# A change to a kernel

A Trainium2 kernel in Tile for eight cores. Each change is traced through the code before it is run; then its result is given, and at the end why.

## The inputs

From the reference program:

~~~python
kernel_name = 'mk_prb_d1_jaxref_r8_a6505d'
~~~

The reference program's inputs, by name, type and shape, before any split over the cores:

~~~text
L0_attn_x: bfloat16 [2, 2048, 128]
L0_attn_Wq: bfloat16 [128, 128]
L0_attn_Wk: bfloat16 [128, 128]
L0_attn_Wv: bfloat16 [128, 128]
L0_attn_Wo: bfloat16 [128, 128]
L0_attn_Wf: bfloat16 [16, 128]
L0_attn_delta: bfloat16 [16]
L0_attn_norm_weight: bfloat16 [128]
L0_ffn_Wr: bfloat16 [8, 128]
L0_ffn_W1: bfloat16 [8, 512, 128]
L0_ffn_W2: bfloat16 [8, 128, 512]
L0_ffn_W3: bfloat16 [8, 512, 128]
~~~

## The kernel

This version passes the check below. Parts that the changes do not touch are left out, as marked.

~~~python
import numpy as np
import ml_dtypes
from concourse import mybir, bass
from concourse.replica_groups import get_cc_xor_peer_info
AF = mybir.ActivationFunctionType
ALU = mybir.AluOpType
AX = mybir.AxisListType
F32, BF, F16 = mybir.dt.float32, mybir.dt.bfloat16, mybir.dt.float16
ACT = mybir.EngineType.Activation
POOL = mybir.EngineType.Pool
ALLC = [list(range(8))]
def input_shard_spec():
    e8 = ("core_a", "core_b", "hbm")
    return {
        "L0_attn_x": ("core_a", ("core_b", "hbm"), None),
        "L0_ffn_W1": (e8, None, None),
        "L0_ffn_W2": (e8, None, None),
        "L0_ffn_W3": (e8, None, None),
    }
def _tables():
    p = np.arange(128)
    c = np.arange(128)
# ... lines 23 to 31 left out
    b["code"] = np.tile(8.0 - np.arange(1, 8), 4)[None].repeat(128, 0)
# ... lines 33 to 35 left out
        for k, v in t.items():
            off[k] = (len(tabs), o, o + v.shape[1])
            o += v.shape[1]
        tabs.append(np.concatenate([np.asarray(v, np.float32) for v in t.values()], 1).astype(ml_dtypes.bfloat16))
    g = np.zeros((8, 128, 8), np.float32)
    for r in range(8):
        for q in range(8):
            g[r, :, q] = float(q // 4 == r // 4 and q < r)
    return tabs, off, g
def _decay_table():
    j = np.arange(32)
    t = ((j[:, None, None] > j) & (j[:, None, None] <= j[:, None])).astype(np.float32)
    t[0] = np.where(j > j[:, None], -30000.0, 0.0)
    e = np.zeros((4, 32, 32, 4, 32), np.float32)
    for h in range(4):
        e[h, :, :, h] = t
    return e.reshape(128, 4096).astype(ml_dtypes.bfloat16)
ORDER = """
t6 0S 23D 15D 14D 35D 1S 2S 17O 31P 46D 20O 38D 3S 36D 16O 32P 39D 37D f4 33P 42D 34A 40D 41D 47D f3 53P 43D 4S 22D 48D 44A 49D 29O 5S 19O 93D 45A
282D 57P 6S 18O 73D 86P 55P 13O 50D 76D 25O 54A 74A 7S 88A 95P 91A 51P 77P 78D 80D 52A 56D 75P 79P 8S 9S 81P 85P 158P 61O 59P 89D 82A 10S 96D 83A 64O
97P 116D 99P 281D 28D 159D 27O 21D 11S 160D 161D 58A 90A 98P 100D 162D 67O 102D 84P 133P 60A 163D 101D 108A 62M 103A 107D 164D 26O 134D 65M 70O 110O
24D f3 165P 92A 166D 168D 173D 109O 104A 105A 167D 135P 12S 106D 30P 130P 87P 137P 170D t18 174A 63S 138A 136A 66S 114P 280D 169D 117D 171D 94D 177D
68M 172D 128P 124P 113O 176D 180D 183D 122P 142D 179P 131A 202P 191P 139D 178P 140D 186D 181P 192D 182P 184P 185P 112O 203D 188P 118P t6 115A 141O
187P 132O 193O 190D 189D 175D 123A 129A 125A 119A 126P 143P 127A 150D 147D 272P 121O 271P 144D 146D 120A 234P 230P 69S 229P t18 236A 145D 212P 276D
275D 274D 111O 151D 273D 245P 231A 223P 71M 222P 148D 72S 217P 153O 278P 277P 232D 283O 266P 247A 155D 219A 284O 214A 239P 285D 152D 225A 255P 235P
268A 246P 241A 198D 156D 211P 267P 261P 213A 149O 237D 154O 286O 287O 288O 263A 215O 224A 157O 279P 269D 289D 257A 262P 205P 248D 218P 204P 216P 250P
207A 290D 291D 251P 206A 194D 292D 226O 264D 208O 252A 256P 293P 240P 201P 233P 200P 220D 249P 300A 253D 195D 199D 258D 196D 294A 265P 295P 221P t6
296A 228P 238P 254P 301P 270P 242D 306A 209P 297A 259P 307D 298D 227P 302A 244P 308P 243P 303A 299P 312A 197O 310P 304D 315D 260P 309P 305P 210P 314D
311P 313A 318O 316D 317D 319O 320S
"""
BANKS = """
warm:0 xT:1 ws:2 tw0:2 tw1:4 tw2:1 tw3:4 xnT0:6 xnT1:7 wa0:3 wa1:3 wa2:3 wa3:1 dl:5 zn:7 vz0:1 vz1:6 ex:4 eL:3 E0:1 E1:0 E2:6 E3:2 kp:7 vp:7 qp:3 kt:6
U0:5 U1:2 U2:1 U3:4 lg:2 rk:1 xg0:7 xg1:5 sr:3 acc0:7 acc1:4 g0r:6 a0_0:2 b0_0:1 a0_1:3 b0_1:2 y1:0 a0_2:6 b0_2:6 y2:6 a1_0:1 b1_0:0 a1_1:5 b1_1:3
a1_2:1 b1_2:7 a2_0:6 b2_0:2 a2_1:7 b2_1:0 a2_2:7 b2_2:1 a3_0:2 b3_0:3 a3_1:6 b3_1:4 a3_2:4 b3_2:4 A0:4 A1:6 A2:0 A3:7 oT:5 ssq0:1 ssq1:3 yc0:0 yc1:3
"""
class _Sched:
    ENG = {"D": "DVE", "A": "ACT", "O": "POOL", "P": "PE", "S": "SP", "M": "DMA"}
    def __init__(self):
        self.ops, self.wr = [], {}
    def op(self, eng, fn, r=(), w=(), ps=(), lat=None, pri=0, tbl=None):
        eng = eng if isinstance(eng, dict) else dict([eng])
        i = len(self.ops)
        deps = set()
        for k in r:
            deps |= set(self.wr[k])
        for k in w:
            self.wr.setdefault(k, []).append(i)
        self.ops.append(dict(i=i, eng=eng, fn=fn, deps=sorted(deps), ps=tuple(ps), lat=lat, pri=pri, tbl=tbl))
        return i
    def run(self, act_set, filler, order):
        done = set()
        for word in order.split():
            if word[0] == "f":
                for _ in range(int(word[1:])):
                    filler()
            elif word[0] == "t":
                act_set(int(word[1:]))
            else:
                i, e = int(word[:-1]), self.ENG[word[-1]]
                assert i not in done and e in self.ops[i]["eng"] and done.issuperset(self.ops[i]["deps"])
                done.add(i)
                self.ops[i]["fn"](e)
        assert len(done) == len(self.ops)
def kernel(tc, ins, outs):
# ... lines 100 to 105 left out
    emd = nc.inline_tensor(_decay_table(), name="ctab_e")
    def act_set(k):
        return nc.scalar.add_instruction(mybir.InstLoadActFuncSet(
            name=nc.get_next_instruction_name(), act_func_set_id=k, engine=ACT, ins=[], outs=[]))
    with (
        tc.sbuf_pool(name="wrk", bufs=1) as wp,
        tc.psum_pool(name="mm", bufs=1) as pm,
        tc.manual_schedule(),
    ):
        sc_ = _Sched()
        op = sc_.op
        ENG = {"DVE": nc.vector, "ACT": nc.scalar, "POOL": nc.gpsimd, "PE": nc.tensor, "SP": nc.sync}
        pst = {}
        bank = dict(w.split(":") for w in BANKS.split())
        def ps(name, shape=(128, 512), dt=F32):
            if name not in pst:
                pst[name] = pm.tile(list(shape), dt, name="mmt", tag="mm" + bank[name])
            return pst[name]
        def sb(name, shape, dt=BF):
            return wp.tile(list(shape), dt, name=name)
        def V(n, k=1.0):
            return ("DVE", 69 + n * 1.042 * k)
        def cp(e, o, i):
            (nc.scalar.copy if e == "ACT" else ENG[e].tensor_copy)(o, i)
        def evac(n):
            return {"ACT": 52 + n * 0.833, "DVE": 65 + n * 1.042}
        def mmc(n, cnt=1):
            return ("PE", cnt * max(n / 1.95 + 3, 27))
        xm = sb("xm", [128, 4, 128])
# ... lines 135 to 142 left out
        st = {}
        def load(name, dst, src, t):
            nload.append(name)
            op(("SP", 1), lambda e: nc.sync.dma_start(out=dst, in_=src), w=[name], lat=t, pri=10 ** 8 - 10 ** 6 * len(nload))
# ... lines 147 to 159 left out
        def ldgate(e):
            pid = st["pid"] = nc.sync.partition_id()
            nc.sync.dma_start(out=gate[:], in_=gtd[bass.ds(pid, 1)].rearrange("o p r -> (o p) r"))
        op(("SP", 20), ldgate, w=["gate"], lat=9000, pri=10 ** 6)
        def C(k):
            t, a, b = off[k]
            return ctb[:, a:b]
        op(("POOL", 390), lambda e: None, w=["pool0"], pri=10 ** 7)
        ident = sb("ident", [128, 128])
        ones = sb("ones", [128, 128])
# ... lines 170 to 177 left out
        def ms(name, t, v, d, eng="DVE", pri=5000):
            op((eng, d), lambda e: ENG[e].memset(t, v), w=[name], pri=pri)
# ... lines 180 to 195 left out
        id16 = sb("id16", [128, 128], F16)
        op(("POOL", 230), lambda e: nc.gpsimd.tensor_copy(id16[:], ident[:]), r=["ident"], w=["id16"])
        for k in range(3):
            op(("PE", 263), lambda e, k=k: nc.tensor.matmul(ps("warm")[:], lhsT=zrow[:, 0:128], rhs=zrow[:], start=True, stop=True), r=["zrow"], w=[f"warm{k}"], ps=["warm"], pri=10 ** 6 - k)
        xT = sb("xT", [128, 4, 128])
        op(("PE", 264), lambda e: [nc.tensor.transpose(ps("xT", (128, 4, 128), BF)[:, c], xm[:, c], ident[:]) for c in range(4)], r=["xm", "ident"], w=["xTp"], ps=["xT"])
        op(evac(512), lambda e: cp(e, xT[:], ps("xT")[:]), r=["xTp"], w=["xT"], ps=["xT"])
        st6 = sb("st6", [128, 4, 6], F32)
        mv = sb("mv", [128, 4, 2], F32)
        for c in range(4):
            op(("DVE", 202), lambda e, c=c: nc.vector.bn_stats(st6[:, c], xm[:, c]), r=["xm"], w=[f"st{c}"])
        for c in range(4):
            op(("DVE", 75), lambda e, c=c: nc.vector.bn_aggr(mv[:, c], st6[:, c]), r=[f"st{c}"], w=["mv"])
        rstd = sb("rstd", [128, 4], F32)
        rs1 = sb("rs1", [128, 4], F32)
        rs2 = sb("rs2", [128, 4], F32)
        op(("DVE", 70), lambda e: nc.vector.tensor_scalar(rs1[:], mv[:, :, 1], 1e-5, None, op0=ALU.add), r=["mv"], w=["rs1"])
        op(("ACT", 97), lambda e: nc.scalar.activation(rs2[:], rs1[:], AF.Ln), r=["rs1"], w=["rs2"], tbl=6)
        op(("ACT", 97), lambda e: nc.scalar.activation(rstd[:], rs2[:], AF.Exp, scale=-0.5), r=["rs2"], w=["rstd"], tbl=6)
        wm1, wm2 = sb("wm1", [8, 1], F32), sb("wm2", [8, 1], F32)
        wrc, whi, wlo = sb("wrc", [8, 128], F32), sb("whi", [8, 128]), sb("wlo", [8, 128])
        op(V(128), lambda e: nc.vector.tensor_reduce(wm1[:], wr[:], axis=AX.X, op=ALU.add), r=["wr"], w=["wm1"])
        op(V(1), lambda e: nc.vector.tensor_scalar(wm2[:], wm1[:], 1.0 / 128.0, None, op0=ALU.mult), r=["wm1"], w=["wm2"])
        op(V(128), lambda e: nc.vector.tensor_scalar(wrc[:], wr[:], wm2[:], None, op0=ALU.subtract), r=["wm2"], w=["wrc"])
# ... lines 220 to 223 left out
        def t_ws(e):
            t = ps("ws", (128, 32), BF)
            nc.tensor.transpose(t[:, 0:16], wf[:], ident[0:16, 0:16])
            nc.tensor.transpose(t[:, 16:24], whi[:], ident[0:8, 0:8])
            nc.tensor.transpose(t[:, 24:32], wlo[:], ident[0:8, 0:8])
        op(("PE", 200), t_ws, r=["wf", "whi", "wlo", "ident"], w=["wsp"], ps=["ws"])
        op(evac(32), lambda e: cp(e, wsT[:], ps("ws")[:]), r=["wsp"], w=["wsT"], ps=["ws"])
        wown = sb("wown", [128, 4, 384])
        wall = sb("wall", [128, 4, 8, 384])
        def t_w(f):
            def go(e):
                t = ps(f"tw{f}", (128, 3, 128), BF)
                nc.tensor.transpose(t[:, 0], w1n[:, f], ident[:])
                nc.tensor.transpose(t[:, 1], w3n[:, f], ident[:])
                nc.tensor.transpose(t[:, 2], w2n[:].rearrange("d (p f) -> d f p", f=4)[:, f], ident[:])
            return go
        for f in range(4):
            op(("PE", 198), t_w(f), r=["w1n", "w3n", "w2n", "ident"], w=[f"tw{f}"], ps=[f"tw{f}"], pri=8000 if f == 0 else 0)
            op({"ACT": 371, "DVE": 265}, lambda e, f=f: cp(e, wown[:, f].rearrange("p (k c) -> p k c", k=3), ps(f"tw{f}")[:]), r=[f"tw{f}"], w=[f"wown{f}"], ps=[f"tw{f}"], pri=8000 if f == 0 else 0)
        colw = tc.collective(replica_groups=ALLC, shared_outs=[wall[:]], sems=4)
        def bcw(f):
            def go(e):
                if f == 0:
                    st["cw"] = colw.__enter__()
                cc = st["cw"]
                inc = cc.remote_dma_broadcast_einops(wall[:, f], wown[:, f], remote_sem=cc.sems[f], repeat="R p c -> S p R c")
                cc.wait_inc(cc.sems[f], inc, acquire=[wall[:, f]])
                if f == 3:
                    colw.__exit__(None, None, None)
            return go
        for f in range(4):
            op(("POOL", 80), bcw(f), r=[f"wown{f}"] + ([f"bc{f-1}"] if f else []), w=[f"bc{f}"], lat=0, pri=10 ** 5 - f)
            op(("DMA", 2220), lambda e: None, r=[f"bc{f}"] + ([f"wd{f-1}"] if f else ["emd"]), w=[f"wd{f}"], lat=0)
            op(("SP", 1), lambda e: None, r=[f"wd{f}"], w=[f"wall{f}"], lat=900 if f == 0 else 400)
        xn = sb("xn", [128, 4, 128])
        nbias = sb("nbias", [128, 4], F32)
        op(V(4), lambda e: nc.vector.scalar_tensor_tensor(nbias[:], mv[:, :, 0], -1.0, rstd[:], op0=ALU.mult, op1=ALU.mult), r=["mv", "rstd"], w=["nbias"])
        xnT = sb("xnT", [128, 512])
        for c in range(4):
            op({"DVE": 223, "ACT": 387}, lambda e, c=c: nc.scalar.activation(xn[:, c], xm[:, c], AF.Identity, scale=rstd[:, c:c + 1], bias=nbias[:, c:c + 1]) if e == "ACT" else
               nc.vector.tensor_scalar(xn[:, c], xm[:, c], mv[:, c, 0:1], rstd[:, c:c + 1], op0=ALU.subtract, op1=ALU.mult), r=["mv", "rstd", "xm", "nbias"], w=[f"xn{c}"])
            op(("PE", 66), lambda e, c=c: nc.tensor.transpose(ps(f"xnT{c//2}", (128, 2, 128), BF)[:, c % 2], xn[:, c], ident[:]), r=[f"xn{c}"], w=[f"xnTp{c//2}"], ps=[f"xnT{c//2}"])
        for k in range(2):
            op(evac(256), lambda e, k=k: cp(e, xnT[:].rearrange("d (p c) -> d c p", c=4)[:, 2 * k:2 * k + 2], ps(f"xnT{k}")[:]), r=[f"xnTp{k}"], w=["xnT"], ps=[f"xnT{k}"])
        xns = ["xn0", "xn1", "xn2", "xn3"]
        waT = sb("waT", [128, 3, 128])
# ... lines 270 to 272 left out
        for k in range(4):
            op(("PE", 66), lambda e, k=k: nc.tensor.transpose(ps(f"wa{k}", (128, 128), BF)[:], wa[:, k], ident[:]), r=[f"wa{k}", "ident"], w=[f"waTp{k}"], ps=[f"wa{k}"])
        op(evac(128), lambda e: cp(e, wvf[:, :, 0:32].rearrange("d h (r v) -> d h r v", r=4), ps("wa2")[:].rearrange("d (r h v) -> d h r v", r=4, h=4)), r=["waTp2"], w=["wvf"], ps=["wa2"])
        op(evac(16), lambda e: cp(e, wvf[:, :, 32:36], wfT.rearrange("d (r h) -> d h r", r=4)), r=["wsT"], w=["wvf"])
        for k in (1, 2, 0):
            op(evac(128), lambda e, k=k: cp(e, waT[:, k], ps(f"wa{k}")[:]), r=[f"waTp{k}"], w=[f"waT{k}"], ps=[f"wa{k}"])
        op(V(1), lambda e: nc.vector.tensor_copy(nwf[:], nw[:]), r=["nw"], w=["nwf"])
        op(V(128), lambda e: nc.vector.tensor_scalar(woT[:], ps("wa3")[:], nwf[:], None, op0=ALU.mult), r=["waTp3", "nwf"], w=["woT"], ps=["wa3"])
        dl = sb("dl", [128, 20], F32)
        def t_dl(e):
            t = ps("dl", (128, 20))
            nc.tensor.matmul(t[:, 0:16], lhsT=ones[0:1, :], rhs=drow[:], start=True, stop=True, skip_group_check=True)
            for h in range(4):
                nc.tensor.matmul(t[32 * h:32 * h + 32, 16:20], lhsT=ones[0:1, 0:32], rhs=drow[:].rearrange("o (r h) -> o h r", h=4)[:, h],
                                 start=True, stop=True, skip_group_check=True)
        op(("PE", 130), t_dl, r=["ones", "drow"], w=["dlp"], ps=["dl"])
        op(V(20), lambda e: nc.vector.tensor_copy(dl[:], ps("dl")[:]), r=["dlp"], w=["dl"], ps=["dl"])
        op(("PE", 120), lambda e: [nc.tensor.matmul(ps("zn", (128, 4, 16))[:, c], lhsT=xnT[:, 128 * c:128 * c + 128], rhs=wfT, start=True, stop=True) for c in range(4)],
           r=["xnT", "wsT"], w=["znp"], ps=["zn"])
        for k in range(2):
            op(("PE", 190), lambda e, k=k: [nc.tensor.matmul(ps(f"vz{k}", (128, 8, 36))[32 * h:32 * h + 32, s], lhsT=xnT[:, 256 * k + 32 * s:256 * k + 32 * s + 32], rhs=wvf[:, h], start=True, stop=True, skip_group_check=True)
                                                for s in range(8) for h in range(4)], r=["xnT", "wvf"], w=[f"vzp{k}"], ps=[f"vz{k}"])
        z = sb("z", [128, 128], F32)
        op(V(64), lambda e: nc.vector.tensor_tensor(z[:, 64:128].rearrange("p (c h) -> p c h", c=4), ps("zn")[:], dl[:, 0:16].unsqueeze(1).to_broadcast([128, 4, 16]), op=ALU.add), r=["znp", "dl"], w=["z"], ps=["zn"])
        for k in range(2):
            op(V(32), lambda e, k=k: nc.vector.tensor_tensor(z[:, 32 * k:32 * k + 32].rearrange("p (s r) -> p s r", r=4), ps(f"vz{k}")[:, :, 32:36], dl[:, 16:20].unsqueeze(1).to_broadcast([128, 8, 4]), op=ALU.add), r=[f"vzp{k}", "dl"], w=["z"], ps=[f"vz{k}"])
        la, lb, lc = sb("la", [128, 128], F32), sb("lb", [128, 128], F32), sb("lc", [128, 128], F32)
        op(("ACT", 200), lambda e: nc.scalar.activation(la[:], z[:], AF.Abs), r=["z"], w=["la"])
# ... lines 301 to 311 left out
        op(mmc(64), lambda e: nc.tensor.matmul(ps("ex", (128, 64))[:], lhsT=C("SU"), rhs=lf[:, 64:128], start=True, stop=True), r=["lf", "ctb"], w=["exp"], ps=["ex"])
        ex = sb("ex", [128, 64])
# ... lines 314 to 317 left out
        op(("DVE", 140), lambda e: nc.vector.tensor_scalar(lfE[:], lf[:, 0:64], bm6[:, 4:5], bm6[:, 5:6], op0=ALU.mult, op1=ALU.add), r=["lf", "bm6"], w=["lfE"])
        eL = sb("eL", [128, 512])
        a16 = sb("a16", [128, 16], F32)
        op(mmc(128, 4), lambda e: [nc.tensor.matmul(ps("eL")[:, 128 * c:128 * c + 128], lhsT=lf8[:, c], rhs=C("TRI"), start=True, stop=True) for c in range(4)], r=["lf8", "ctb"], w=["eLp"], ps=["eL"])
# ... lines 322 to 324 left out
        E = sb("E", [128, 32, 64])
# ... lines 326 to 330 left out
        op(mmc(128, 4), lambda e: [nc.tensor.matmul(ps("kp", (128, 4, 128))[:, c], lhsT=xnT[:, 128 * c:128 * c + 128], rhs=waT[:, 1], start=True, stop=True) for c in range(4)], r=["xnT", "waT1"], w=["kp"], ps=["kp"])
# ... lines 332 to 335 left out
        op(mmc(128, 4), lambda e: [nc.tensor.matmul(ps("vp", (128, 4, 128))[:, c], lhsT=xnT[:, 128 * c:128 * c + 128], rhs=waT[:, 2], start=True, stop=True) for c in range(4)], r=["xnT", "waT2"], w=["vp"], ps=["vp"])
        op(evac(512), lambda e: cp(e, vn[:], ps("vp")[:]), r=["vp"], w=["vn"], ps=["vp"])
        qT = sb("qT", [128, 512])
        op(mmc(512), lambda e: nc.tensor.matmul(ps("qp")[:], lhsT=waT[:, 0], rhs=xnT[:], start=True, stop=True), r=["xnT", "waT0"], w=["qp"], ps=["qp"])
        op(("ACT", 478), lambda e: nc.scalar.activation(qT[:], ps("qp")[:], AF.Silu), r=["qp"], w=["qT"], ps=["qp"], tbl=18)
        kT = sb("kT", [128, 512])
        op(mmc(512), lambda e: nc.tensor.matmul(ps("kt")[:], lhsT=waT[:, 1], rhs=xnT[:], start=True, stop=True), r=["xnT", "waT1"], w=["ktp"], ps=["kt"])
# ... lines 343 to 347 left out
        op(("PE", 200), lambda e: [nc.tensor.matmul(ps(f"U{u}", (128, 32, 4))[32 * r:32 * r + 32, :, c], lhsT=kd[32 * u:32 * u + 32, c, 32 * r:32 * r + 32], rhs=vn[32 * u:32 * u + 32, c, 32 * r:32 * r + 32],
                                                     start=True, stop=True, skip_group_check=True) for c in range(4) for k in range(4) for r in range(4) for u in ((r + k) % 4,)],
           r=["kd", "vn"], w=["Up"], ps=["U0", "U1", "U2", "U3"])
        U = sb("U", [128, 32, 4, 4], F32)
        for u in range(4):
            op(evac(128), lambda e, u=u: cp(e, U[:, :, :, u], ps(f"U{u}")[:]), r=["Up"], w=["U"], ps=[f"U{u}"])
        S = sb("S", [128, 32, 16])
        op(("DVE", 1116), lambda e: nc.vector.tensor_tensor_scan(S[:].rearrange("p v s -> p (v s)"), ab[:].rearrange("p v s -> p (v s)"), U[:].rearrange("p v c u -> p (v c u)"), 0.0, op0=ALU.mult, op1=ALU.add), r=["U", "ab"], w=["S"])
# ... lines 356 to 361 left out
        op(V(32), lambda e: nc.vector.tensor_copy(snd[:], S[:, :, 15]), r=["S"], w=["snd"])
        sts, sta = sb("sts", [128, 8, 32]), sb("sta", [128, 8], F32)
        cols = tc.collective(replica_groups=ALLC, shared_outs=[sta[:], sts[:]], sems=2)
        def bca(e):
            cc = st["cs"] = cols.__enter__()
            inc = cc.remote_dma_broadcast_einops(sta[:].unsqueeze(2), snda[:], remote_sem=cc.sems[0], repeat="R p c -> S p R c")
            cc.wait_inc(cc.sems[0], inc, acquire=[sta[:]])
        op(("POOL", 750), bca, r=["snda", "bc3", "wall3"], w=["bca"], lat=600, pri=10 ** 5)
        def bcs(e):
            cc = st["cs"]
            inc = cc.remote_dma_broadcast_einops(sts[:], snd[:], remote_sem=cc.sems[1], repeat="R p c -> S p R c")
            cc.wait_inc(cc.sems[1], inc, acquire=[sts[:]])
            cols.__exit__(None, None, None)
# ... lines 375 to 380 left out
        def mmlg(e):
            t = ps("lg", (128, 4, 8))
            for c in range(4):
                nc.tensor.matmul(t[:, c], lhsT=xT[:, c], rhs=wsT[:, 16:24], start=True, stop=False)
                nc.tensor.matmul(t[:, c], lhsT=xT[:, c], rhs=wsT[:, 24:32], start=False, stop=True)
        op(mmc(8, 8), mmlg, r=["xT", "wsT"], w=["lgp"], ps=["lg"])
        lg, lm = sb("lg", [128, 4, 8], F32), sb("lm", [128, 4], F32)
        oh0, oh1 = sb("oh0", [128, 4, 7], F32), sb("oh1", [128, 4, 7], F32)
        em = sb("em", [128, 4], F32)
        oh = ohp[:, 21:49].rearrange("p (c e) -> p c e", c=4)
        code = C("code").rearrange("p (c e) -> p c e", c=4)
        def b7(t):
            return t[:].unsqueeze(2).to_broadcast([128, 4, 7])
        op(V(32), lambda e: nc.vector.tensor_tensor(lg[:], ps("lg")[:], rstd[:].unsqueeze(2).to_broadcast([128, 4, 8]), op=ALU.mult), r=["lgp", "rstd"], w=["lg"], ps=["lg"])
        op(V(28), lambda e: nc.vector.tensor_reduce(lm[:], lg[:, :, 1:8], axis=AX.X, op=ALU.max), r=["lg"], w=["lm"])
        op(V(28), lambda e: nc.vector.tensor_tensor(oh0[:], lg[:, :, 1:8], b7(lm), op=ALU.is_equal), r=["lm", "lg"], w=["oh0"])
        op(V(28), lambda e: nc.vector.tensor_tensor(oh1[:], oh0[:], code, op=ALU.mult), r=["oh0", "ctb"], w=["oh1"])
        op(V(28), lambda e: nc.vector.tensor_reduce(em[:], oh1[:], axis=AX.X, op=ALU.max), r=["oh1"], w=["em"])
        op(V(28), lambda e: nc.vector.tensor_tensor(oh, code, b7(em), op=ALU.is_equal), r=["em", "ohp0"], w=["oh"])
        def mmrk(e):
            t = ps("rk", (128, 28))
            nc.tensor.matmul(t[:], lhsT=C("triS"), rhs=ohp[:, 21:49], start=True, stop=False)
            for k in range(1, 4):
                nc.tensor.matmul(t[:], lhsT=ones[:], rhs=ohp[:, 21 - 7 * k:49 - 7 * k], start=False, stop=(k == 3))
        op(mmc(28, 4), mmrk, r=["oh", "ohp0", "ones", "ctb"], w=["rkp"], ps=["rk"])
        rk28, rk = sb("rk28", [128, 4, 7], F32), sb("rk", [128, 4], F32)
        s1, s2, bad, slot = (sb(n, [128, 4], F32) for n in ("s1", "s2", "bad", "slot"))
        slh = sb("slh", [128, 4], F16)
        op(V(28), lambda e: nc.vector.tensor_tensor(rk28[:], ps("rk")[:].rearrange("p (c e) -> p c e", c=4), oh, op=ALU.mult), r=["rkp", "oh"], w=["rk28"], ps=["rk"])
        op(V(28), lambda e: nc.vector.tensor_reduce(rk[:], rk28[:], axis=AX.X, op=ALU.add), r=["rk28"], w=["rk"])
        op(V(4), lambda e: nc.vector.tensor_scalar(s1[:], em[:], -128.0, 896.0, op0=ALU.mult, op1=ALU.add), r=["em"], w=["s1"])
        op(V(4), lambda e: nc.vector.tensor_scalar(bad[:], rk[:], 127.5, 4096.0, op0=ALU.is_gt, op1=ALU.mult), r=["rk"], w=["bad"])
        op(V(4), lambda e: nc.vector.tensor_tensor(s2[:], s1[:], rk[:], op=ALU.add), r=["rk", "s1"], w=["s2"])
        op(V(4), lambda e: nc.vector.tensor_tensor(slot[:], s2[:], bad[:], op=ALU.add), r=["s2", "bad"], w=["slot"])
        op(V(4), lambda e: nc.vector.tensor_tensor(slh[:], s2[:], bad[:], op=ALU.add), r=["s2", "bad"], w=["slh"])
        gd, gth, gr = (sb(n, [128, 4], F32) for n in ("gd", "gth", "gr"))
        g0 = sb("g0", [128, 4], F16)
        op(V(4), lambda e: nc.vector.tensor_tensor(gd[:], lg[:, :, 0], lm[:], op=ALU.subtract), r=["lg", "lm"], w=["gd"])
        op(("ACT", 97), lambda e: nc.scalar.activation(gth[:], gd[:], AF.Tanh, scale=0.5), r=["gd"], w=["gth"], tbl=18)
        op(V(4), lambda e: nc.vector.tensor_scalar(gr[:], gth[:], -0.5, 0.5, op0=ALU.mult, op1=ALU.add), r=["gth"], w=["gr"])
        op(V(4), lambda e: nc.vector.tensor_scalar(g0[:], gth[:], 0.5, 0.5, op0=ALU.mult, op1=ALU.add), r=["gth"], w=["g0"])
        G = sb("G", [128, 4, 896])
        xg = sb("xg", [128, 896])
        for c in range(4):
            op(("DVE", 363), lambda e, c=c: nc.vector.tensor_scalar(G[:, c], iot[:], slot[:, c:c + 1], None, op0=ALU.is_equal), r=["slot", "iot"], w=[f"G{c}"])
            for k in range(2):
                op(mmc(448), lambda e, c=c, k=k: nc.tensor.matmul(ps(f"xg{k}", (128, 448))[:], lhsT=xn[:, c], rhs=G[:, c, 448 * k:448 * k + 448], start=(c == 0), stop=(c == 3)),
                   r=[f"xn{c}", f"G{c}"] + ([f"xgp{k}"] if c else []), w=[f"xgp{k}"], ps=[f"xg{k}"])
        for k in range(2):
            op(evac(448), lambda e, k=k: cp(e, xg[:, 448 * k:448 * k + 448], ps(f"xg{k}")[:]), r=[f"xgp{k}"], w=["xg"], ps=[f"xg{k}"])
        def mmsr(e):
            t = ps("sr")
            for c in range(4):
                nc.tensor.matmul(t[:, 128 * c:128 * c + 128], lhsT=slh[:, c:c + 1].to_broadcast([128, 128]), rhs=id16[:], start=(c == 0), stop=True, skip_group_check=True)
        op(mmc(128, 4), mmsr, r=["slh", "id16"], w=["srp"], ps=["sr"])
        srow = sb("srow", [128, 512], F16)
        op({"ACT": 613, "DVE": 602}, lambda e: nc.scalar.activation(srow[:], ps("sr")[:], AF.Identity, bias=negp[:]) if e == "ACT" else
           nc.vector.tensor_scalar(srow[:], ps("sr")[:], negp[:], None, op0=ALU.add), r=["srp", "negp"], w=["srow"], ps=["sr"])
        GT = sb("GT", [128, 7, 512])
        for e_ in range(7):
            op({"DVE": 202, "POOL": 1452}, lambda e, k=e_: ENG[e].tensor_scalar(GT[:, k], srow[:], 128.0 * k, None, op0=ALU.is_equal), r=["srow"], w=[f"GT{e_ // 4}"])
        def w1(f, e):
            return wall[:, f, e, 0:128]
        def w3(f, e):
            return wall[:, f, e, 128:256]
        def w2(f, e):
            return wall[:, f, e, 256:384]
        G0P = False
        OFF = ((0, 1), (0, 0), (1, 0))
        def acc(k):
            return ps(f"acc{k}", (128, 2, 128))
        for k in range(2):
            op(mmc(128, 2), lambda e, k=k: [nc.tensor.matmul(acc(k)[:, c], lhsT=ident[:], rhs=xm[:, 2 * k + c], start=(c == 0), stop=False, skip_group_check=True) for c in range(2)], r=["xm", "ident"], w=[f"acc0{k}"], ps=[f"acc{k}"])
        op(mmc(128, 4), lambda e: [nc.tensor.matmul(ps("g0r", (128, 4, 128))[:, c], lhsT=g0[:, c:c + 1].to_broadcast([128, 128]), rhs=id16[:], start=(c == 0), stop=True, skip_group_check=True) for c in range(4)],
           r=["g0", "id16"], w=["g0r"], ps=["g0r"])
        xn0 = sb("xn0", [128, 512])
        if G0P:
            g0s = sb("g0s", [128, 512], F16)
            op(evac(512), lambda e: cp(e, g0s[:].rearrange("p (q c) -> p c q", c=4), ps("g0r")[:]), r=["g0r"], w=["g0s"], ps=["g0r"])
            op({"POOL": 1138, "DVE": 332}, lambda e: ENG[e].tensor_tensor(xn0[:], xnT[:], g0s[:], op=ALU.mult), r=["g0s", "xnT"], w=["xn0"])
        else:
            op(V(512), lambda e: nc.vector.tensor_tensor(xn0[:].rearrange("p (q c) -> p c q", c=4), xnT[:].rearrange("p (q c) -> p c q", c=4), ps("g0r")[:], op=ALU.mult), r=["g0r", "xnT"], w=["xn0"], ps=["g0r"])
        ES = ((0,), (1, 2, 3, 4), (5, 6, 7))
        def ffn(f, g):
            es = ES[g]
            n = 512 if g == 0 else 128 * len(es)
            nm = f"{f}_{g}"
            s_, h_ = sb("sl" + nm, [128, n]), sb("hh" + nm, [128, n])
            xin, xib = (["xnT"], ["xn0"]) if g == 0 else (["xg"], ["xg"])
            def up(which, wfn):
                def go(e):
                    t = ps(which + nm, (128, n))
                    if g == 0:
                        nc.tensor.matmul(t[:], lhsT=wfn(f, 0), rhs=(xnT if which == "a" else xn0)[:], start=True, stop=True)
                    else:
                        for j, ex_ in enumerate(es):
                            nc.tensor.matmul(t[:, 128 * j:128 * j + 128], lhsT=wfn(f, ex_), rhs=xg[:, 128 * ex_ - 128:128 * ex_], start=True, stop=True, skip_group_check=True)
                return go
            d = mmc(512) if g == 0 else mmc(128, len(es))
            op(d, up("a", w1), r=xin + [f"wall{f}"], w=["a" + nm], ps=["a" + nm])
            op(d, up("b", w3), r=xib + [f"wall{f}"], w=["b" + nm], ps=["b" + nm])
            op(("ACT", 52 + 0.833 * n), lambda e: nc.scalar.activation(s_[:], ps("a" + nm)[:], AF.Silu), r=["a" + nm], w=["sl" + nm], ps=["a" + nm], tbl=18)
            if (f, g) in OFF:
                b_ = sb("bb" + nm, [128, n])
                op(evac(n), lambda e: cp(e, b_[:], ps("b" + nm)[:]), r=["b" + nm], w=["bb" + nm], ps=["b" + nm])
                op(("POOL", 32 + 2.16 * n), lambda e: nc.gpsimd.tensor_tensor(h_[:], b_[:], s_[:], op=ALU.mult), r=["bb" + nm, "sl" + nm], w=["hh" + nm])
            else:
                op(V(n), lambda e: nc.vector.tensor_tensor(h_[:], ps("b" + nm)[:], s_[:], op=ALU.mult), r=["b" + nm, "sl" + nm], w=["hh" + nm], ps=["b" + nm])
            def down(js):
                def go(e):
                    for j in js:
                        if g:
                            nc.tensor.matmul(ps(f"y{g}", (128, 4, 128))[:, j], lhsT=h_[:, 128 * j:128 * j + 128], rhs=w2(f, es[j]), start=(f == 0 and j == 0), stop=(f == 3), skip_group_check=True)
                        else:
                            nc.tensor.matmul(acc(j // 2)[:, j % 2], lhsT=h_[:].rearrange("p (q c) -> p c q", c=4)[:, j], rhs=w2(f, 0), start=False, stop=(f == 3), skip_group_check=True)
                return go
            if g:
                op(mmc(128, n // 128), down(range(n // 128)), r=["hh" + nm] + ([f"y{g}_{f-1}"] if f else []), w=[f"y{g}_{f}"], ps=[f"y{g}"])
            else:
                for k in range(2):
                    op(mmc(128, 2), down((2 * k, 2 * k + 1)), r=["hh" + nm, f"acc0{k}"], w=[f"acc{k}"], ps=[f"acc{k}"])
        for f in range(4):
            for g in range(3):
                ffn(f, g)
        Pm = [sb(f"P{r}", [128, 512]) for r in range(4)]
        for k in range(2):
            op(("PE", 405), lambda e, k=k: [nc.tensor.matmul(ps(f"A{r}")[:, 32 * s:32 * s + 32], lhsT=kx[32 * r:32 * r + 32, s].rearrange("p h i -> p (h i)"), rhs=qT[32 * r:32 * r + 32, 32 * s:32 * s + 32],
                                                             start=True, stop=True, skip_group_check=True) for s in range(16) for r in (2 * k, 2 * k + 1)], r=["kx", "qT"], w=[f"A{2*k}", f"A{2*k+1}"], ps=[f"A{2*k}", f"A{2*k+1}"])
        for r in range(4):
            op(V(512), lambda e, r=r: nc.vector.tensor_tensor(Pm[r][:].rearrange("p (s i) -> p s i", i=32), ps(f"A{r}")[:].rearrange("p (s i) -> p s i", i=32), Ev[:, r], op=ALU.mult), r=[f"A{r}", "E"], w=[f"P{r}"], ps=[f"A{r}"])
        def oT():
            return ps("oT")
        for k in range(2):
            op(("PE", 405), lambda e, k=k: [nc.tensor.matmul(oT()[32 * r:32 * r + 32, 32 * s:32 * s + 32], lhsT=vb[:, s, r].rearrange("p h d -> p (h d)"), rhs=Pm[r][:, 32 * s:32 * s + 32],
                                                             start=(s == 0), stop=False, skip_group_check=True) for s in range(16) for r in (2 * k, 2 * k + 1)], r=[f"P{2*k}", f"P{2*k+1}", "vb"], w=[f"oTz{k}", "oTa"], ps=["oT"])
        op(("PE", 890), lambda e: [nc.tensor.matmul(oT()[32 * r:32 * r + 32, 32 * s:32 * s + 32], lhsT=Sm[32 * r:32 * r + 32, :, s - 1], rhs=qt[32 * r:32 * r + 32, s], start=False, stop=False, skip_group_check=True) for s in range(1, 16) for r in range(4)],
           r=["Sm", "qt", "oTz0", "oTz1"], w=["oTa"], ps=["oT"])
        gm, sf = sb("gm", [128, 8], F32), [sb(f"sf{k}", [128, 16], F32) for k in range(3)]
        for k in range(3):
            ms(f"sf{k}i", sf[k][:], 1.0, 24)
        op({"DVE": 77, "POOL": 195}, lambda e: ENG[e].tensor_scalar(gm[:], sta[:], 1.0, None, op0=ALU.subtract), r=["bca"], w=["gm"])
        op({"DVE": 77, "POOL": 162}, lambda e: ENG[e].tensor_tensor(gm[:], gm[:], gate[:], op=ALU.mult), r=["gm", "gate"], w=["gm2"])
        op({"DVE": 77, "POOL": 195}, lambda e: ENG[e].tensor_scalar(sf[0][:, 0:8], gm[:], 1.0, None, op0=ALU.add), r=["gm2", "sf0i"], w=["sf0"])
        for k in range(2):
            op({"DVE": 77, "POOL": 162}, lambda e, k=k: ENG[e].tensor_tensor(sf[k + 1][:, 0:8], sf[k][:, 0:8], sf[k][:, 1 << k:8 + (1 << k)], op=ALU.mult), r=[f"sf{k}", f"sf{k + 1}i"], w=[f"sf{k + 1}"])
        cf = sb("cf", [128, 8], F32)
        op({"DVE": 77, "POOL": 162}, lambda e: ENG[e].tensor_tensor(cf[:], sf[2][:, 1:9], sf[2][:, 5:13], op=ALU.mult), r=["sf2"], w=["cf0"])
        op({"DVE": 77, "POOL": 162}, lambda e: ENG[e].tensor_tensor(cf[:], cf[:], gate[:], op=ALU.mult), r=["cf0", "gate"], w=["cf"])
        sg, sc = sb("sg", [128, 32, 8], F32), sb("sc", [128, 32], F32)
        Sd = sb("Sd", [128, 128])
        op({"POOL": 798, "DVE": 340}, lambda e: ENG[e].tensor_tensor(sg[:], sts[:].rearrange("p r v -> p v r"), cf[:].unsqueeze(1).to_broadcast([128, 32, 8]), op=ALU.mult), r=["bcs", "cf"], w=["sg"])
        op(V(256), lambda e: nc.vector.tensor_reduce(sc[:], sg[:], axis=AX.X, op=ALU.add), r=["sg"], w=["sc"])
        op({"DVE": 202, "POOL": 442}, lambda e: ENG[e].tensor_tensor(Sd[:].rearrange("p (r v) -> p r v", r=4), sc[:].unsqueeze(1).to_broadcast([128, 4, 32]),
                                                           C("BD").rearrange("p (r v) -> p r v", r=4), op=ALU.mult), r=["sc", "ctb"], w=["Sd"])
        op(mmc(512), lambda e: nc.tensor.matmul(oT()[:], lhsT=Sd[:], rhs=qc[:].rearrange("p s i -> p (s i)"), start=False, stop=True, skip_group_check=True), r=["Sd", "qc", "oTa"], w=["oT"], ps=["oT"])
        ob, o2 = sb("ob", [128, 512]), sb("o2", [128, 512])
        r2, rr = sb("r2", [128, 2, 256], F32), sb("rr", [128, 2, 256], F32)
        def hv(t, k):
            return t.rearrange("p (q c) -> p q c", c=4)[:, :, 2 * k:2 * k + 2]
        def h2(t, k):
            return t[:, k].rearrange("p (q c) -> p q c", c=2)
        for k in range(2):
            op(("ACT", 265), lambda e, k=k: nc.scalar.activation(hv(o2[:], k), hv(oT()[:], k), AF.Square), r=["oT"], w=[f"o2{k}"], ps=["oT"])
            op(mmc(256), lambda e, k=k: nc.tensor.matmul(ps(f"ssq{k}", (128, 256))[:].rearrange("p (q c) -> p q c", c=2), lhsT=ones[:], rhs=hv(o2[:], k), start=True, stop=True), r=[f"o2{k}", "ones"], w=[f"ssq{k}"], ps=[f"ssq{k}"])
            op(("ACT", 400), lambda e, k=k: nc.scalar.activation(r2[:, k], ps(f"ssq{k}")[:], AF.Ln, scale=1.0 / 128.0, bias=epsb[:]), r=[f"ssq{k}", "epsb"], w=[f"r2{k}"], ps=[f"ssq{k}"], tbl=6)
            op(("ACT", 265), lambda e, k=k: nc.scalar.activation(rr[:, k], r2[:, k], AF.Exp, scale=-0.5), r=[f"r2{k}"], w=[f"rr{k}"], tbl=6)
            op(V(256), lambda e, k=k: nc.vector.tensor_tensor(hv(ob[:], k), hv(oT()[:], k), h2(rr, k), op=ALU.mult), r=["oT", f"rr{k}"], w=[f"ob{k}"], ps=["oT"])
            op(mmc(128, 2), lambda e, k=k: [nc.tensor.matmul(acc(k)[:, c], lhsT=ob[:].rearrange("p (q c) -> p c q", c=4)[:, 2 * k + c], rhs=woT[:], start=False, stop=True, skip_group_check=True) for c in range(2)],
               r=[f"ob{k}", "woT", f"acc0{k}"], w=[f"acc{k}"], ps=[f"acc{k}"])
        res = sb("res", [128, 512])
        ys = sb("ys", [128, 7, 128])
        op(evac(512), lambda e: cp(e, ys[:, 0:4], ps("y1")[:]), r=["y1_3"], w=["ys0"], ps=["y1"])
        op(evac(384), lambda e: cp(e, ys[:, 4:7], ps("y2")[:, 0:3]), r=["y2_3"], w=["ys1"], ps=["y2"])
        for k, es in enumerate(((0, 1, 2, 3), (4, 5, 6))):
            for hf in range(2):
                op(mmc(128, 2 * len(es)), lambda e, es=es, hf=hf: [nc.tensor.matmul(ps(f"yc{hf}", (128, 2, 128))[:, c], lhsT=GT[:, ee, 256 * hf + 128 * c:256 * hf + 128 * c + 128], rhs=ys[:, ee], start=(ee == 0 and c == 0), stop=(ee == 6), skip_group_check=True)
                                                 for c in range(2) for ee in es], r=[f"GT{k}", f"ys{k}"] + ([f"yc0{hf}"] if k else []), w=[f"yc{k}{hf}"], ps=[f"yc{hf}"])
        as_ = sb("as_", [128, 4, 128], F32)
        for k in range(2):
            op(evac(256), lambda e, k=k: cp(e, as_[:, 2 * k:2 * k + 2], acc(k)[:]), r=[f"acc{k}"], w=[f"as{k}"], ps=[f"acc{k}"])
        for c in range(4):
            op(("DVE", 263), lambda e, c=c: nc.vector.scalar_tensor_tensor(res[:, 128 * c:128 * c + 128], ps(f"yc{c // 2}")[:, c % 2], gr[:, c:c + 1], as_[:, c], op0=ALU.mult, op1=ALU.add), r=[f"yc0{c // 2}", f"yc1{c // 2}", "gr", f"as{c // 2}"], w=[f"res{c // 2}"], ps=[f"yc{c // 2}"])
        every = sb("every", [128, 8, 512])
        colo = tc.collective(replica_groups=ALLC, shared_outs=[every[:]], sems=2)
        def gather(k):
            def go(e):
                if k == 0:
                    st["co"] = colo.__enter__()
                cc = st["co"]
                for arm in tc.SwitchCoreId([POOL]):
                    rank = arm.logical % 8
                    if rank:
                        peer = get_cc_xor_peer_info(arm.logical, rank, node_id_4=arm.node_id_4)
                        cc.remote_dma(every[:, rank, 256 * k:256 * k + 256], res[:, 256 * k:256 * k + 256], remote_sem=cc.sems[k], pid=peer.peer_pid,
                                      routing_id=peer.peer_routing_id, dma_engine_mask=peer.peer_dma_mask)
                    else:
                        inc = sum(bin(get_cc_xor_peer_info(arm.logical + r, r, node_id_4=arm.node_id_4).peer_dma_mask).count("1") for r in range(1, 8))
                        cc.wait_entry_barrier(synchronizes=[every[:]])
                        cc.wait_inc(cc.sems[k], inc, acquire=[every[:, 1:8, 256 * k:256 * k + 256]])
                if k == 1:
                    colo.__exit__(None, None, None)
            return go
        for k in range(2):
            op(("POOL", 300), gather(k), r=[f"res{k}", "bcs"] + (["every0"] if k else []), w=[f"every{k}"], lat=2000)
        ov = out[:, :, :].rearrange("b (q p c) d -> p (b q) (c d)", q=4, c=4)
        def store(e):
            with tc.If(st["pid"] == 0):
                for k in range(2):
                    nc.sync.dma_start(out=ov[:, 0, 256 * k:256 * k + 256], in_=res[:, 256 * k:256 * k + 256])
                for k in range(2):
                    nc.sync.dma_start(out=ov[:, 1:8, 256 * k:256 * k + 256], in_=every[:, 1:8, 256 * k:256 * k + 256])
        op(("SP", 2000), store, r=["res0", "res1", "every0", "every1"])
        sc_.run(act_set, lambda: nc.tensor.matmul(ps("warm")[:, 0:256], lhsT=zrow[:, 0:128], rhs=zrow[:, 0:256], start=True, stop=True), ORDER)
~~~

## The check

Each version is built for the chip and then run in the instruction-level simulator with its race detector on. The run must end, and the outputs must be finite and agree with the reference within bounds. A version can fail by a data race, a semaphore race, a deadlock, NaN or inf, wrong values, a read of memory that it has not written, or a refusal by the build. The simulator fills memory that was never written with NaN and refuses most reads of bytes that still belong to an earlier tile. Tile gives a tile its slot at its first write; tiles of one tag take their slots in the order in which the code first writes them, while other ready work may be reordered; a deadlock over slots is found when the kernel is built.

## Change 1, to the kernel above

~~~diff
--- before.py
+++ after.py
@@ -51,23 +51,25 @@
         e[h, :, :, h] = t
     return e.reshape(128, 4096).astype(ml_dtypes.bfloat16)
 ORDER = """
-t6 0S 23D 15D 14D 35D 1S 2S 17O 31P 46D 20O 38D 3S 36D 16O 32P 39D 37D f4 33P 42D 34A 40D 41D 47D f3 53P 43D 4S 22D 48D 44A 49D 29O 5S 19O 93D 45A
-282D 57P 6S 18O 73D 86P 55P 13O 50D 76D 25O 54A 74A 7S 88A 95P 91A 51P 77P 78D 80D 52A 56D 75P 79P 8S 9S 81P 85P 158P 61O 59P 89D 82A 10S 96D 83A 64O
-97P 116D 99P 281D 28D 159D 27O 21D 11S 160D 161D 58A 90A 98P 100D 162D 67O 102D 84P 133P 60A 163D 101D 108A 62M 103A 107D 164D 26O 134D 65M 70O 110O
-24D f3 165P 92A 166D 168D 173D 109O 104A 105A 167D 135P 12S 106D 30P 130P 87P 137P 170D t18 174A 63S 138A 136A 66S 114P 280D 169D 117D 171D 94D 177D
-68M 172D 128P 124P 113O 176D 180D 183D 122P 142D 179P 131A 202P 191P 139D 178P 140D 186D 181P 192D 182P 184P 185P 112O 203D 188P 118P t6 115A 141O
-187P 132O 193O 190D 189D 175D 123A 129A 125A 119A 126P 143P 127A 150D 147D 272P 121O 271P 144D 146D 120A 234P 230P 69S 229P t18 236A 145D 212P 276D
-275D 274D 111O 151D 273D 245P 231A 223P 71M 222P 148D 72S 217P 153O 278P 277P 232D 283O 266P 247A 155D 219A 284O 214A 239P 285D 152D 225A 255P 235P
-268A 246P 241A 198D 156D 211P 267P 261P 213A 149O 237D 154O 286O 287O 288O 263A 215O 224A 157O 279P 269D 289D 257A 262P 205P 248D 218P 204P 216P 250P
-207A 290D 291D 251P 206A 194D 292D 226O 264D 208O 252A 256P 293P 240P 201P 233P 200P 220D 249P 300A 253D 195D 199D 258D 196D 294A 265P 295P 221P t6
-296A 228P 238P 254P 301P 270P 242D 306A 209P 297A 259P 307D 298D 227P 302A 244P 308P 243P 303A 299P 312A 197O 310P 304D 315D 260P 309P 305P 210P 314D
-311P 313A 318O 316D 317D 319O 320S
+t6 0S 14D 1S 2S 3S 4S 5S 6S 7S 8S 9S 10S 11S 12S 21D 15D 16O 17O 32P 18O 29O 19O 36D f5 33P 20O 38D 37D 31P 26O 35D 34A 40D 30P 41D 42D 39D 46D 53P
+43D 25O 47D 44A 22D 59P 48D 45A 54A 55P 73D 49D 78A 86P 50D 95P 76D 80A 51P 74D 77P 96D 88A 79P 61O 23D 56D 75P 27O 52A 81P 91A 85P 93D 158P 82D 83A
+64O 57P 89A 84P 90A 159D 97P 99P 58A 160D 116D 161D 98P 100D 60A 130P 162D 102D 101D 92A 163D 87P 108D 137P 103A 164D 62M 104A 168D 173D 165P 107D
+304P 105A 133P 166D 94D 112O 167D 106D 278D 169D 170D 113O f3 114P 135P 305D 171D 279D 117D 177D 124P 67O t18 174A 109O 138A 134D 178P 65M 63S 136A
+111O 118P 139D 179P 131A 180D 142O 128P 172D 183D 182P 191P 28D 176D 186D 181P 184P 280D 140D 187P 68M 66S 24D 175D 13O 192D 185P t6 115A 119A 129A
+200P 70O 132O 188P 189D 120A 126P 122P 201D 190A 121O 125A 150D 143P 155D 194O 71M 69S 203P 127A 141D 145D 221P 123A 146D 269P 151D 144D 306D 205A
+147D 270P 156D 197O 272D 223A 209P 220P 273D 227P 72S 237P 274D 307P 153O 148D t18 229A 260P 110O 222A 210P 228P 281O 211A 259P 271D 149O 243P 212A
+202P 282D 193D 253P 261A 199D 276P 308D 283D 309A 152D 284D 245A 275P 230D 154O 157O 277P 204A 285D 286D 239A 287D 262D 213O 248P 255A 232P 288D 238P
+250A 215P 289D 244P 217A 240D 264P 290O 216P 234A 254P 206O 246D 214P 266A 291P 256D 249P 231P 298A 247P 224O 292A 218D 207P 299P 265P 251D 233P 208P
+267D 242P 196O 263P 235D 293P t6 300A 225P 257P 219P 294A 195D 236P 312D 252P 301A 241P 295A 268P 198D 310P 314P 296D 313A 302D 297P 316P 318D 303P
+226P 258P 320D 311P 321D 315P 319D 324O 317P 323D 322D 325O 326S
 """
 BANKS = """
-warm:0 xT:1 ws:2 tw0:2 tw1:4 tw2:1 tw3:4 xnT0:6 xnT1:7 wa0:3 wa1:3 wa2:3 wa3:1 dl:5 zn:7 vz0:1 vz1:6 ex:4 eL:3 E0:1 E1:0 E2:6 E3:2 kp:7 vp:7 qp:3 kt:6
-U0:5 U1:2 U2:1 U3:4 lg:2 rk:1 xg0:7 xg1:5 sr:3 acc0:7 acc1:4 g0r:6 a0_0:2 b0_0:1 a0_1:3 b0_1:2 y1:0 a0_2:6 b0_2:6 y2:6 a1_0:1 b1_0:0 a1_1:5 b1_1:3
-a1_2:1 b1_2:7 a2_0:6 b2_0:2 a2_1:7 b2_1:0 a2_2:7 b2_2:1 a3_0:2 b3_0:3 a3_1:6 b3_1:4 a3_2:4 b3_2:4 A0:4 A1:6 A2:0 A3:7 oT:5 ssq0:1 ssq1:3 yc0:0 yc1:3
+warm:0 xT:1 ws:2 tw0:2 tw1:3 tw2:4 tw3:1 xnT0:6 xnT1:7 wa0:3 wa1:5 wa2:4 wa3:4 dl:5 zn:6 vz0:5 vz1:7 ex:4 eL:1 E0:7 E1:6 E2:0 E3:7 kp:2 vp:3 qp:7 kt:1
+U0:1 U1:5 U2:4 U3:3 lg:2 rk:7 xg0:5 xg1:3 sr:0 g0r:2 a0_0:1 b0_0:2 acc0:4 acc1:6 a0_1:1 b0_1:7 y1:5 a0_2:5 b0_2:3 y2:1 a1_0:2 b1_0:6 a1_1:6 b1_1:6
+a1_2:0 b1_2:3 a2_0:0 b2_0:6 a2_1:2 b2_1:2 a2_2:1 b2_2:0 a3_0:5 b3_0:4 a3_1:4 b3_1:3 a3_2:1 b3_2:1 A0:5 A1:0 A2:7 A3:4 oT:7 ssq0:0 ssq1:2 cnt:6 ov0:7
+ov1:3 yc0:5 yc1:4
 """
+OVT = 6
 class _Sched:
     ENG = {"D": "DVE", "A": "ACT", "O": "POOL", "P": "PE", "S": "SP", "M": "DMA"}
     def __init__(self):
@@ -240,6 +242,8 @@
         for f in range(4):
             op(("PE", 198), t_w(f), r=["w1n", "w3n", "w2n", "ident"], w=[f"tw{f}"], ps=[f"tw{f}"], pri=8000 if f == 0 else 0)
             op({"ACT": 371, "DVE": 265}, lambda e, f=f: cp(e, wown[:, f].rearrange("p (k c) -> p k c", k=3), ps(f"tw{f}")[:]), r=[f"tw{f}"], w=[f"wown{f}"], ps=[f"tw{f}"], pri=8000 if f == 0 else 0)
+        CAP = 128
+        PE_, DVE_ = mybir.EngineType.PE, mybir.EngineType.DVE
         colw = tc.collective(replica_groups=ALLC, shared_outs=[wall[:]], sems=4)
         def bcw(f):
             def go(e):
@@ -449,8 +453,6 @@
         OFF = ((0, 1), (0, 0), (1, 0))
         def acc(k):
             return ps(f"acc{k}", (128, 2, 128))
-        for k in range(2):
-            op(mmc(128, 2), lambda e, k=k: [nc.tensor.matmul(acc(k)[:, c], lhsT=ident[:], rhs=xm[:, 2 * k + c], start=(c == 0), stop=False, skip_group_check=True) for c in range(2)], r=["xm", "ident"], w=[f"acc0{k}"], ps=[f"acc{k}"])
         op(mmc(128, 4), lambda e: [nc.tensor.matmul(ps("g0r", (128, 4, 128))[:, c], lhsT=g0[:, c:c + 1].to_broadcast([128, 128]), rhs=id16[:], start=(c == 0), stop=True, skip_group_check=True) for c in range(4)],
            r=["g0", "id16"], w=["g0r"], ps=["g0r"])
         xn0 = sb("xn0", [128, 512])
@@ -492,13 +494,13 @@
                         if g:
                             nc.tensor.matmul(ps(f"y{g}", (128, 4, 128))[:, j], lhsT=h_[:, 128 * j:128 * j + 128], rhs=w2(f, es[j]), start=(f == 0 and j == 0), stop=(f == 3), skip_group_check=True)
                         else:
-                            nc.tensor.matmul(acc(j // 2)[:, j % 2], lhsT=h_[:].rearrange("p (q c) -> p c q", c=4)[:, j], rhs=w2(f, 0), start=False, stop=(f == 3), skip_group_check=True)
+                            nc.tensor.matmul(acc(j // 2)[:, j % 2], lhsT=h_[:].rearrange("p (q c) -> p c q", c=4)[:, j], rhs=w2(f, 0), start=(f == 0 and j % 2 == 0), stop=False, skip_group_check=True)
                 return go
             if g:
                 op(mmc(128, n // 128), down(range(n // 128)), r=["hh" + nm] + ([f"y{g}_{f-1}"] if f else []), w=[f"y{g}_{f}"], ps=[f"y{g}"])
             else:
                 for k in range(2):
-                    op(mmc(128, 2), down((2 * k, 2 * k + 1)), r=["hh" + nm, f"acc0{k}"], w=[f"acc{k}"], ps=[f"acc{k}"])
+                    op(mmc(128, 2), down((2 * k, 2 * k + 1)), r=["hh" + nm] + ([f"acc0{k}"] if f else []), w=[f"acc{k}"] + ([] if f else [f"acc0{k}"]), ps=[f"acc{k}"])
         for f in range(4):
             for g in range(3):
                 ffn(f, g)
@@ -547,6 +549,43 @@
             op(V(256), lambda e, k=k: nc.vector.tensor_tensor(hv(ob[:], k), hv(oT()[:], k), h2(rr, k), op=ALU.mult), r=["oT", f"rr{k}"], w=[f"ob{k}"], ps=["oT"])
             op(mmc(128, 2), lambda e, k=k: [nc.tensor.matmul(acc(k)[:, c], lhsT=ob[:].rearrange("p (q c) -> p c q", c=4)[:, 2 * k + c], rhs=woT[:], start=False, stop=True, skip_group_check=True) for c in range(2)],
                r=[f"ob{k}", "woT", f"acc0{k}"], w=[f"acc{k}"], ps=[f"acc{k}"])
+        cnt, cnti = sb("cnt", [128, 7], F32), sb("cnti", [128, 1], mybir.dt.int32)
+        op(mmc(7, 4), lambda e: [nc.tensor.matmul(ps("cnt", (128, 7))[:], lhsT=ones[:], rhs=oh[:, c], start=(c == 0), stop=(c == 3)) for c in range(4)], r=["oh", "ones"], w=["cntp"], ps=["cnt"])
+        op(V(7), lambda e: nc.vector.tensor_copy(cnt[:], ps("cnt")[:]), r=["cntp"], w=["cnt"], ps=["cnt"])
+        op(V(7), lambda e: nc.vector.tensor_reduce(cnti[:], cnt[:], axis=AX.X, op=ALU.max), r=["cnt"], w=["cnti"])
+        def overflow(e):
+            big = nc.values_load(cnti[0:1, 0:1], engines=[PE_, ACT, DVE_], min_val=0, max_val=512)
+            late, lx, dg, mx = sb("late", [128, 4], F32), sb("lx", [128, 4], F32), sb("dg", [128, 4, 128]), sb("mx", [128, 512])
+            xx, hv_, yv, xb = sb("xx", [128, 512]), sb("hv_", [128, 512]), sb("yv", [128, 512]), sb("xb", [128, 4, 128])
+            with tc.If(big > CAP):
+                act_set(18)
+                nc.vector.tensor_scalar(late[:], rk[:], CAP - 0.5, None, op0=ALU.is_gt)
+                nc.vector.tensor_tensor(late[:], late[:], gr[:], op=ALU.mult)
+                for x_ in range(1, 8):
+                    nc.vector.tensor_scalar(lx[:], em[:], float(x_), None, op0=ALU.is_equal)
+                    nc.vector.tensor_tensor(lx[:], lx[:], late[:], op=ALU.mult)
+                    for c in range(4):
+                        nc.vector.tensor_scalar(dg[:, c], ident[:], lx[:, c:c + 1], None, op0=ALU.mult)
+                    nc.tensor.matmul(ps("ov0")[:], lhsT=ones[:], rhs=dg[:].rearrange("k c p -> k (c p)"), start=True, stop=True)
+                    nc.vector.tensor_tensor(xx[:].rearrange("d (p c) -> d c p", c=4), xnT[:].rearrange("d (p c) -> d c p", c=4), ps("ov0", (128, 4, 128))[:], op=ALU.mult)
+                    for f in range(4):
+                        nc.tensor.matmul(ps("ov0")[:], lhsT=w1(f, x_), rhs=xnT[:], start=True, stop=True)
+                        nc.scalar.activation(hv_[:], ps("ov0")[:], AF.Silu)
+                        nc.tensor.matmul(ps("ov0")[:], lhsT=w3(f, x_), rhs=xx[:], start=True, stop=True)
+                        nc.vector.tensor_tensor(hv_[:], ps("ov0")[:], hv_[:], op=ALU.mult)
+                        nc.tensor.matmul(ps("ov1")[:], lhsT=w2(f, x_), rhs=hv_[:], start=(x_ == 1 and f == 0), stop=(x_ == 7 and f == 3))
+                nc.vector.tensor_copy(yv[:], ps("ov1")[:])
+                for c in range(4):
+                    nc.tensor.transpose(ps("ov0", (128, 4, 128), BF)[:, c], yv[:].rearrange("d (p c) -> d c p", c=4)[:, c], ident[:])
+                nc.vector.tensor_tensor(xb[:], ps("ov0", (128, 4, 128), BF)[:], xm[:], op=ALU.add)
+                nc.vector.tensor_copy(xm[:], xb[:])
+                if OVT != 18:
+                    act_set(OVT)
+        op(("PE", 700), overflow, r=["cnti", "gr", "em", "rk", "xm", "xnT", "ones", "rstd", "ident"] + [f"xn{c}" for c in range(4)] + [f"xTp"] + [f"st{c}" for c in range(4)] + [f"wall{f}" for f in range(4)], w=["ovf"], ps=["ov0", "ov1"])
+        op(("DVE", 210), lambda e: None, r=["cnti"], w=["ovfd"])
+        op(("ACT", 220), lambda e: None, r=["cnti"], w=["ovfa"])
+        for k in range(2):
+            op(mmc(128, 2), lambda e, k=k: [nc.tensor.matmul(acc(k)[:, c], lhsT=ident[:], rhs=xm[:, 2 * k + c], start=False, stop=True, skip_group_check=True) for c in range(2)], r=["ovf", "ident", f"acc0{k}"], w=[f"acc{k}"], ps=[f"acc{k}"])
         res = sb("res", [128, 512])
         ys = sb("ys", [128, 7, 128])
         op(evac(512), lambda e: cp(e, ys[:, 0:4], ps("y1")[:]), r=["y1_3"], w=["ys0"], ps=["y1"])
~~~

### Trace

1. Hunks in order.
- `ORDER` is replaced and now ends at `326S`. `BANKS` is replaced, with new names `cnt:6 ov0:7 ov1:3`. `OVT = 6` is added.
- `CAP = 128`, `PE_` and `DVE_` are added near the `wall` collective.
- The two ops that seeded `acc{k}` with `xm` through `ident` are removed.
- The `down` matmuls of group 0 take `start=(f == 0 and j % 2 == 0), stop=False`. The f = 0 op now writes `acc0{k}`, and later ones read it.
- New `cnt`, `cnti`, an `overflow` op (PSUM `ov0`, `ov1`; SBUF `late, lx, dg, mx, xx, hv_, yv, xb`), two empty ops, and two matmul ops that add `xm` into `acc{k}`.

2. Does the op count fit `ORDER`? The old list ran to 320, so it held 321 ops. Two go and eight come: `cntp`, `cnt`, `cnti`, `overflow`, `ovfd`, `ovfa` and two `acc` matmul ops. That gives 327 ops, 0 to 326. Counting back from store = 326: gathers 324-325, `res` 320-323, `as_` 318-319, `yc` 314-317, `ys` 312-313, `xm` adds 310-311, empties 308-309, overflow 307, `cnti` 306, `cnt` 305, `cntp` 304. The letters `304P 305D 306D 307P 308D 309A 310P` match the engines, and 304, 305, 306, 307 stand in that order. The numbering agrees.

3. Is `acc` still started correctly without the seed? For f = 0, j = 0 the matmul into `acc(0)[:, 0]` has `start=True`. It clears the bank's written-bits. j = 1 writes `[:, 1]` with `start=False` onto clear bits and overwrites, as the Trainium skill's PSUM page describes. j = 2 and j = 3 do the same for `acc(1)`. At f = 1 the op reads `acc0{k}`, so it comes later and accumulates; f = 3 does likewise. The `ob` matmuls and the new `xm` matmuls name `acc0{k}` in `r`, so neither can precede the start. All are on TensorE, whose matmuls complete in program order. The group holds the FFN's group 0, attention and residual terms.

4. Is bank 7 free when `ov0` is first written, at op 307? Counting back, 269-270 are the `A` matmuls, 271-274 the `P` products, 275-276 the first `oT` matmuls. `ORDER` has `270P`, then `273D` (the reader of `A2`, bank 7), then `274D 307P`, and `276P` only later. So `A2` is finished with before `ov0`, and `oT` (bank 7) begins after it. No bank-7 cycle appears among these three.

5. Are the overflow operands produced first? `rk`, `em`, `gr`, `xm`, `xnT`, `ones`, `ident` and all `wall{f}` are in the dependency list. `late` is written by the first `tensor_scalar` before it is read, `lx` per `x_`, and `dg[:, c]` for c = 0..3 before the matmul reads it. `mx` is never used. Rewriting `xm` is guarded by listing its `bn_stats` readers, the `xTp` op and the four `xn{c}`. These SBUF uses close.

6. Does `overflow` reach the builder at all? `tc.If(big > CAP)` is a runtime condition on a loaded register value. Its Python body is traced whatever the counts are at run time. Every call in it has to build, even if no expert exceeds 128 tokens.

7. What shape does `ps("ov0", ...)` give on each call? The helper reads `if name not in pst: pst[name] = pm.tile(list(shape), dt, ...)` and then `return pst[name]`. The cache key is the name only; shape and dtype of later calls are ignored. Trip `x_ = 1`: `ps("ov0")[:]` is the first call, so `ov0` is fixed at `[128, 512]`, F32. The matmul into it has lhsT `[128,128]` and rhs `[128,512]`, which matches.

8. The next line reads `ps("ov0", (128, 4, 128))[:]`. It gets the cached tile, an AP `[128, 512]`. The output and first input, `xx[:].rearrange("d (p c) -> d c p", c=4)` and the `xnT` one, are `[128, 4, 128]`. Three operands of one `tensor_tensor` thus have shapes `[128,4,128]`, `[128,4,128]` and `[128,512]`. The element counts agree at 512, so a count-only check would let this one by; a shape check would not.

9. Is the later use milder? After the seven trips: `nc.tensor.transpose(ps("ov0", (128, 4, 128), BF)[:, c], yv...[:, c], ident[:])`. The cached tile is F32 `[128, 512]`, so `[:, c]` selects a single F32 column, one element per partition, instead of `[128, 128]` in BF. The input is a bf16 `[128, 128]` block. The transpose must produce 128 columns and the destination has one. The dtype is wrong too: the Trainium skill's PSUM page says a transpose writes the input dtype uncast, and here the output is F32 for bf16 input. Counts of 128 against 1 disagree, which even a lenient check would catch.

10. Could an earlier call have created `ov0` in another shape? `ov0` occurs only inside `overflow`, and `BANKS` only maps its bank. Contrast `ps("xT", (128, 4, 128), BF)`, whose first call already gives the shape, and the later `ps("xT")[:]` relies on the cache. The helper works that way there; for `ov0` the first call has the default shape. The mismatch stands.

11. Remaining places. `ov1` is used only as `[128, 512]` F32, and its group starts at `x_ == 1, f == 0` and stops at `x_ == 7, f == 3`. `cnt` is `[128, 7]` everywhere; `oh[:, c]` is `[128, 7]`. `cnti` is int32 from a max, so no low-precision sum. New SBUF is about 7 KiB per partition; the total cannot be formed from the printed lines. `_tables` is partly left out and does not touch this.

12. Weighing. The `ov0` shape and dtype mismatch is met while tracing the kernel, on every schedule and for any input, ahead of any simulation. If the builder checked nothing, the branch might not run and the result could pass, but a transpose of `[128,128]` into one F32 column is very unlikely to be accepted. The forecast is a refusal by the build.

Verdict before the run: the build refuses it (chance of passing: 6 in 100).

### Result

The version was refused by the build.

~~~text
AssertionError: matmul output free dimension mismatch: expected 128 (rhs free dimension), but got 1
~~~

## Trying a fix

Step 9 of the trace found this. Expected 128 is the free size of the rhs in the transpose of yv; got 1 is the output, column c of ov0, cached as [128, 512] F32 by its first call. Step 8's multiply reads ov0 through the same slip.

~~~diff
--- before.py
+++ after.py
@@ -568,5 +568,5 @@
                         nc.vector.tensor_scalar(dg[:, c], ident[:], lx[:, c:c + 1], None, op0=ALU.mult)
                     nc.tensor.matmul(ps("ov0")[:], lhsT=ones[:], rhs=dg[:].rearrange("k c p -> k (c p)"), start=True, stop=True)
-                    nc.vector.tensor_tensor(xx[:].rearrange("d (p c) -> d c p", c=4), xnT[:].rearrange("d (p c) -> d c p", c=4), ps("ov0", (128, 4, 128))[:], op=ALU.mult)
+                    nc.vector.tensor_tensor(xx[:].rearrange("d (p c) -> d c p", c=4), xnT[:].rearrange("d (p c) -> d c p", c=4), ps("ov0")[:].rearrange("d (c p) -> d c p", c=4), op=ALU.mult)
                     for f in range(4):
                         nc.tensor.matmul(ps("ov0")[:], lhsT=w1(f, x_), rhs=xnT[:], start=True, stop=True)
@@ -577,6 +577,6 @@
                 nc.vector.tensor_copy(yv[:], ps("ov1")[:])
                 for c in range(4):
-                    nc.tensor.transpose(ps("ov0", (128, 4, 128), BF)[:, c], yv[:].rearrange("d (p c) -> d c p", c=4)[:, c], ident[:])
-                nc.vector.tensor_tensor(xb[:], ps("ov0", (128, 4, 128), BF)[:], xm[:], op=ALU.add)
+                    nc.tensor.matmul(ps("ov0")[:, 128 * c:128 * c + 128], lhsT=yv[:].rearrange("d (p c) -> d c p", c=4)[:, c], rhs=ident[:], start=True, stop=True)
+                nc.vector.tensor_tensor(xb[:], ps("ov0")[:].rearrange("p (c d) -> p c d", c=4), xm[:], op=ALU.add)
                 nc.vector.tensor_copy(xm[:], xb[:])
                 if OVT != 18:
~~~

Every use of ov0 now has the cached F32 [128, 512] shape, viewed in three dimensions where needed. A matmul of a yv block against ident yields the same bf16 values transposed, in 128 F32 columns, so no second tile enters bank 7. No space is added. What remains is whatever the refusal hid: the runtime branch on three engines, the new bank order and the unseen SBUF total. These leave moderate risk, but a pass is likelier. Chance of passing: 73 in 100.

The patched version passed the check.

The run confirms that the three rewritten `ov0` lines build and pass together; the patched version was not run on a chip. The patch cures the fault and gives up only the transpose instruction, replaced by a matmul with `ident` into F32 columns. The hunk for `xx` was not tested alone, so it is not proven necessary. Whether the simulated inputs enter `tc.If(big > CAP)` is not shown. `mx` is an unused tile that could go.

## Why change 1 failed

`ps` keys its cache on the name alone, so the first call fixes shape and dtype, and the build checks the output shape of a traced matmul or transpose, one in a runtime branch included. Before the change, the printed names that were called again either repeated their first shape or, like `xT`, relied on it deliberately. `ov0` and the branch that misuses it came with the change.

On a chip. The build refuses this version, so no program exists and nothing reaches a chip.

The trace in hindsight. The forecast was right. Step 9 decided it; step 7 supplied the cache rule and step 6 the tracing of the branch.

Step 11 is wrong in one figure: the new SBUF tiles are six of 1 KiB per partition (`dg`, `mx`, `xx`, `hv_`, `yv`, `xb`) and four small ones, so about 6 KiB, not 7. The verdict did not rest on it.

The product of step 8 was traced before the assertion without being refused. What a later stage would do with it stays open, since the patched version rewrites it too. Step 11 left the space total open because of left-out lines; the patched version, with the same SBUF tiles, shows that they fit.

To carry over. When a change reuses one PSUM name through a caching helper with different shapes or dtypes, find the first call and check every later index and dtype against the tile it made, including calls in a branch that may never run.
